# Retimed attention schedule with an earlier weigh step, per-side q/k scratch writes, and the value sum for the field term moved to GpSimd

A Trainium2 kernel in raw Bass, reviewed for correctness before it was run.

## The reference

~~~python
import numpy as np
import jax
import jax.numpy as jnp
def _softmax(x, axis=-1):
    return jax.nn.softmax(x, axis=axis)
def _gelu(x):
    return jax.nn.gelu(x, approximate=True)
def _silu(x):
    return jax.nn.silu(x)
def _sigmoid(x):
    return jax.nn.sigmoid(x)
def _layernorm(x, axis=-1, eps=1e-05):
    m = jnp.mean(x, axis=axis, keepdims=True)
    v = jnp.var(x, axis=axis, keepdims=True)
    return (x - m) / jnp.sqrt(v + eps)
def _scatter_add(tgt, idx, src, axis=0):
    return tgt.at[idx].add(src)
def _segment_sum(src, seg, n):
    return jax.ops.segment_sum(src, seg, n)
kernel_name = 'mk_cond_resid_d2_seqx_r4_f615aa'
def setup_inputs(seed: int=0):
    np.random.seed(seed)
    _w = jnp.asarray
    def _rec_inputs():
        import jax
        import jax.numpy as jnp
        _rk = jax.random.key(seed)
        x = -0.0002928 + 1 * jax.random.normal(jax.random.fold_in(_rk, 1), (4, 512, 256), jnp.float32)
        _lenS = 512 - jax.random.randint(jax.random.fold_in(_rk, 7), (4,), 0, max(1, 512 // 4) + 1, jnp.int32)
        _lenS2 = 512 - jax.random.randint(jax.random.fold_in(_rk, 8), (4,), 0, max(1, 512 // 4) + 1, jnp.int32)
        cond_256 = -0.0209273 + 1.04763 * jax.random.normal(jax.random.fold_in(_rk, 11), (4, 64), jnp.float32)
        return (x, cond_256)
    x, cond_256 = _rec_inputs()
    def _L0_cond_setup():
        import jax, jax.numpy as jnp
        import numpy as np
        B, S, E, H, CD = (4, 256, 256, 16, 64)
        HD = E // H
        FIELD_COHERENCE = 0.7
        COH_THRESHOLD = 0.5
        FIELD_COUPLING = 0.3
        def _layernorm(x, g, b, eps=1e-05):
            mu = x.mean(-1, keepdims=True)
            var = ((x - mu) ** 2).mean(-1, keepdims=True)
            return (x - mu) * jax.lax.rsqrt(var + eps) * g + b
        key = jax.random.key(seed)
        ks = jax.random.split(key, 10)
        s = 0.02
        f32 = jnp.float32
        return {'x': jax.random.normal(ks[0], (B, S, E), f32), 'consciousness_state': jax.random.normal(ks[1], (B, CD), f32), 'Wqkv': jax.random.normal(ks[2], (3 * E, E), f32) * s, 'bqkv': jnp.zeros((3 * E,), f32), 'Wout': jax.random.normal(ks[3], (E, E), f32) * s, 'bout': jnp.zeros((E,), f32), 'Wc1': jax.random.normal(ks[4], (E, E + CD), f32) * s, 'bc1': jnp.zeros((E,), f32), 'Wc2': jax.random.normal(ks[5], (H, E), f32) * s, 'bc2': jnp.zeros((H,), f32), 'We1': jax.random.normal(ks[6], (E, CD), f32) * s, 'be1': jnp.zeros((E,), f32), 'We2': jax.random.normal(ks[7], (E, E), f32) * s, 'be2': jnp.zeros((E,), f32), 'ln_g': jnp.ones((E,), f32), 'ln_b': jnp.zeros((E,), f32)}
    _L0_cond_all = _L0_cond_setup()
    _L0_cond_in = {k: v for k, v in _L0_cond_all.items() if k in ('Wqkv', 'bqkv', 'Wout', 'bout', 'Wc1', 'bc1', 'Wc2', 'bc2', 'We1', 'be1', 'We2', 'be2', 'ln_g', 'ln_b')}
    del _L0_cond_all
    def _L1_cond_setup():
        import jax, jax.numpy as jnp
        import numpy as np
        EPS = 1e-08
        def hamilton(q1, q2):
            w1, x1, y1, z1 = (q1[..., i, :] for i in range(4))
            w2, x2, y2, z2 = (q2[..., i, :] for i in range(4))
            w = w1 * w2 - x1 * x2 - y1 * y2 - z1 * z2
            x = w1 * x2 + x1 * w2 + y1 * z2 - z1 * y2
            y = w1 * y2 - x1 * z2 + y1 * w2 + z1 * x2
            z = w1 * z2 + x1 * y2 - y1 * x2 + z1 * w2
            return jnp.stack([w, x, y, z], axis=-2)
        def _normalize(q):
            return q / jnp.sqrt(jnp.sum(q * q, axis=0, keepdims=True) + EPS)
        key = jax.random.key(seed)
        k1, k2, k3, k4 = jax.random.split(key, 4)
        B, T, d_model = (4, 1024, 256)
        quat_dim = d_model // 4
        x = jax.random.normal(k1, (B, T, d_model), dtype=jnp.float32)
        q_left = jax.random.normal(k2, (4, quat_dim), dtype=jnp.float32)
        q_right = jax.random.normal(k3, (4, quat_dim), dtype=jnp.float32)
        spectral_gate = jax.random.uniform(k4, (1, 1, 1, quat_dim), dtype=jnp.float32)
        return {'x': x, 'q_left': q_left, 'q_right': q_right, 'spectral_gate': spectral_gate}
    _L1_cond_all = _L1_cond_setup()
    _L1_cond_in = {k: v for k, v in _L1_cond_all.items() if k in ('q_right', 'spectral_gate')}
    del _L1_cond_all
    return {'x': x, 'cond_256': cond_256, 'L0_cond_Wqkv': _L0_cond_in['Wqkv'], 'L0_cond_bqkv': _L0_cond_in['bqkv'], 'L0_cond_Wout': _L0_cond_in['Wout'], 'L0_cond_bout': _L0_cond_in['bout'], 'L0_cond_Wc1': _L0_cond_in['Wc1'], 'L0_cond_bc1': _L0_cond_in['bc1'], 'L0_cond_Wc2': _L0_cond_in['Wc2'], 'L0_cond_bc2': _L0_cond_in['bc2'], 'L0_cond_We1': _L0_cond_in['We1'], 'L0_cond_be1': _L0_cond_in['be1'], 'L0_cond_We2': _L0_cond_in['We2'], 'L0_cond_be2': _L0_cond_in['be2'], 'L0_cond_ln_g': _L0_cond_in['ln_g'], 'L0_cond_ln_b': _L0_cond_in['ln_b'], 'L1_cond_q_right': _L1_cond_in['q_right'], 'L1_cond_spectral_gate': _L1_cond_in['spectral_gate']}
def reference(x, cond_256, L0_cond_Wqkv, L0_cond_bqkv, L0_cond_Wout, L0_cond_bout, L0_cond_Wc1, L0_cond_bc1, L0_cond_Wc2, L0_cond_bc2, L0_cond_We1, L0_cond_be1, L0_cond_We2, L0_cond_be2, L0_cond_ln_g, L0_cond_ln_b, L1_cond_q_right, L1_cond_spectral_gate):
    import jax
    import jax.numpy as jnp
    def _L0_cond_ref(x, consciousness_state, Wqkv, bqkv, Wout, bout, Wc1, bc1, Wc2, bc2, We1, be1, We2, be2, ln_g, ln_b):
        import jax, jax.numpy as jnp
        import numpy as np
        B, S, E, H, CD = (4, 256, 256, 16, 64)
        HD = E // H
        FIELD_COHERENCE = 0.7
        COH_THRESHOLD = 0.5
        FIELD_COUPLING = 0.3
        def _layernorm(x, g, b, eps=1e-05):
            mu = x.mean(-1, keepdims=True)
            var = ((x - mu) ** 2).mean(-1, keepdims=True)
            return (x - mu) * jax.lax.rsqrt(var + eps) * g + b
        Bb, Ss, Ee = x.shape
        qkv = (x @ Wqkv.T + bqkv).reshape(Bb, Ss, 3, H, HD).transpose(2, 0, 3, 1, 4)
        q, k, v = (qkv[0], qkv[1], qkv[2])
        attn = jax.nn.softmax(jnp.einsum('bhid,bhjd->bhij', q, k) / jnp.sqrt(jnp.float32(HD)), axis=-1)
        cs_exp = jnp.broadcast_to(consciousness_state[:, None, :], (Bb, Ss, CD))
        comb = jnp.concatenate([x, cs_exp], axis=-1)
        coh = jax.nn.sigmoid(jnp.tanh(comb @ Wc1.T + bc1) @ Wc2.T + bc2).transpose(0, 2, 1)
        mod = attn * coh[..., None]
        mod = mod / (mod.sum(-1, keepdims=True) + 1e-08)
        fp = _layernorm(jax.nn.relu(consciousness_state @ We1.T + be1) @ We2.T + be2, ln_g, ln_b)
        pos = jnp.arange(Ss, dtype=jnp.float32)
        inv = 10000.0 ** jnp.repeat(jnp.arange(0, Ee, 2, dtype=jnp.float32) / Ee, 2)
        pe = jnp.sin(pos[:, None] / inv[None, :])
        fa = jax.nn.softmax(jnp.einsum('be,se->bs', fp, pe), axis=-1)
        fi = FIELD_COUPLING * FIELD_COHERENCE
        mod = (1.0 - fi) * mod + fi * fa[:, None, :, None]
        out = jnp.einsum('bhij,bhjd->bhid', mod, v).transpose(0, 2, 1, 3).reshape(Bb, Ss, Ee)
        return out @ Wout.T + bout
    def _L1_cond_ref(x, q_left, q_right, spectral_gate):
        import jax, jax.numpy as jnp
        import numpy as np
        EPS = 1e-08
        def hamilton(q1, q2):
            w1, x1, y1, z1 = (q1[..., i, :] for i in range(4))
            w2, x2, y2, z2 = (q2[..., i, :] for i in range(4))
            w = w1 * w2 - x1 * x2 - y1 * y2 - z1 * z2
            x = w1 * x2 + x1 * w2 + y1 * z2 - z1 * y2
            y = w1 * y2 - x1 * z2 + y1 * w2 + z1 * x2
            z = w1 * z2 + x1 * y2 - y1 * x2 + z1 * w2
            return jnp.stack([w, x, y, z], axis=-2)
        def _normalize(q):
            return q / jnp.sqrt(jnp.sum(q * q, axis=0, keepdims=True) + EPS)
        B, T, d_model = x.shape
        quat_dim = d_model // 4
        x_quat = x.reshape(B, T, 4, quat_dim)
        x_spectral = jnp.fft.fft(x_quat, axis=1)
        x_filtered = jnp.fft.ifft(x_spectral * spectral_gate, axis=1).real.astype(x.dtype)
        q_left_n = _normalize(q_left)
        q_right_n = _normalize(q_right)
        conj_sign = jnp.array([1.0, -1.0, -1.0, -1.0], dtype=x.dtype)[:, None]
        q_right_conj = q_right_n * conj_sign
        x_right = hamilton(x_filtered, q_right_conj)
        x_rotated = hamilton(q_left_n, x_right)
        return x_rotated.reshape(B, T, d_model)
    x = x + _L0_cond_ref(x, cond_256, L0_cond_Wqkv, L0_cond_bqkv, L0_cond_Wout, L0_cond_bout, L0_cond_Wc1, L0_cond_bc1, L0_cond_Wc2, L0_cond_bc2, L0_cond_We1, L0_cond_be1, L0_cond_We2, L0_cond_be2, L0_cond_ln_g, L0_cond_ln_b)
    x = x + _L1_cond_ref(x, cond_256, L1_cond_q_right, L1_cond_spectral_gate)
    return x
_drawn_inputs = setup_inputs
def setup_inputs(seed=0):
    import zlib
    import numpy as np
    out = dict(_drawn_inputs(seed))
    spreads = {'L0_cond_bqkv': (0.0, 0.1),
     'L0_cond_bout': (0.0, 0.1),
     'L0_cond_bc1': (0.0, 2.0),
     'L0_cond_bc2': (0.0, 2.0),
     'L0_cond_be1': (0.0, 0.1),
     'L0_cond_be2': (0.0, 0.1),
     'L0_cond_ln_g': (1.0, 0.2),
     'L0_cond_ln_b': (0.0, 0.1)}
    factors = {'L0_cond_Wqkv': 4.673, 'L0_cond_Wc1': 64.0, 'L0_cond_Wc2': 64.0}
    for name, (base, spread) in spreads.items():
        noise = np.random.default_rng([zlib.crc32(name.encode()), seed]).standard_normal(out[name].shape)
        drawn = base * np.exp(spread * noise) if base else spread * noise
        out[name] = jnp.asarray(drawn.astype(out[name].dtype))
    for name, factor in factors.items():
        out[name] = (out[name] * factor).astype(out[name].dtype)
    return out
~~~

## The kernel before

This version passed the check below.

Parts that the change does not touch are left out, as marked.

~~~python
from contextlib import ExitStack
import concourse.bass as bass
from concourse import mybir
ALU = mybir.AluOpType
ACT = mybir.ActivationFunctionType
AX_X = mybir.AxisListType.X
F32 = mybir.dt.float32
F32R = mybir.dt.float32r
P = 128
B, S, E = 4, 512, 256
H, HD, CD = 16, 16, 64
KT = E // P
IT = S // P
HG = 4
G = H // HG
GF = HG * HD
VW = 32
FI = 0.3 * 0.7
COH_EPS = 1e-8
LN_EPS = 1e-5
SCALE = float(HD) ** -0.5
STEPS = G * IT * HG
GS = IT * HG
LEAD = 24
RING = 8
CUT = 14
TERMS = 4
ZERO_ROW = TERMS * HD
MAX_ROW = P - 1
FRONT_OWN = [(1, "z"), (9, "max1")]
FRONT_TAIL = [(6, "tokens3"), (8, "back1"), (10, "out0"), (12, "out1")]
REST_OWN = [(16, "field"), (23, "tokens0"), (27, "max2"), (39, "tokens1"), (41, "max3"), (43, "back0"),
            (55, "tokens2")]
THIRDS = {"q0": (17, 18, 20), "k0": (21, 22, 24), "v0": (28, 29, 30), "v1": (32, 33, 34),
          "q1": (44, 45, 46), "k1": (48, 49, 50), "coh0": (52, 53, 54), "coh1": (56, 58, 60)}
REST_NEXT = [(steps[0], name) for name, steps in THIRDS.items()] + [(57, "max0")]
SETUP = ["q0", "k0", "cond", "field_pre", "v0", "v1", "norms", "field_pair"]
SETUP_SMAX = [(2, "field_logits"), (4, "q1"), (8, "k1"), (18, "max0"), (20, "coh0"), (22, "coh1")]
SMAX = 3
class Pass:
    def __init__(self, jobs, before, turn):
# ... lines 42 to 48 left out
    def ahead(self, job):
        n = self.names.index(job)
        return self.order[n - 2] if n >= 2 else None
def jobs_of(b, own_front, tail, own_rest, following):
    jobs = []
    if own_rest:
# ... lines 55 to 62 left out
FIRST = Pass([(0, name, 0) for name in SETUP] + [(0, name, 0) for _, name in SETUP_SMAX] + [(1, name, 0) for _, name in FRONT_OWN], 0, 0)
PER_PASS = len(FRONT_OWN + FRONT_TAIL + REST_OWN + REST_NEXT)
# ... lines 65 to 67 left out
LAST = Pass(jobs_of(B - 1, False, True, True, False), len(FIRST.order), B - 1)
# ... lines 69 to 72 left out
LEFT = [[(1, 0), (-1, 1), (-1, 2), (-1, 3)], [(1, 1), (1, 0), (-1, 3), (1, 2)],
        [(1, 2), (1, 3), (1, 0), (-1, 1)], [(1, 3), (-1, 2), (1, 1), (1, 0)]]
RIGHT = [[(1, 0), (1, 1), (1, 2), (1, 3)], [(-1, 1), (1, 0), (-1, 3), (1, 2)],
# ... lines 76 to 85 left out
def build(nc, x, xT, wqkvT, wc1T, wc2T, we2T, woutT, w64, rows, cols, pe_table, identity, fill, out):
    with ExitStack() as ctx:
        def sb(name, shape, dt=F32):
            return ctx.enter_context(nc.sbuf_tensor(name, shape, dt))
        def sem(name):
            return ctx.enter_context(nc.semaphore(name))
# ... lines 92 to 113 left out
        ez = sb("ez", [P, IT * H])
        coh = sb("coh", [P, IT, H])
        maxima = sb("maxima", [P, 2, GS])
        max_rows = sb("max_rows", [GS, P], F32R)
        probs = sb("probs", [P, RING, S])
        v_new = sb("v_new", [P, IT, E])
        o_raw = sb("o_raw", [P, S])
        den = sb("den", [P, IT, HG])
        rden = sb("rden", [P, IT, HG])
        o_tok = sb("o_tok", [P, IT, E])
        oT = sb("oT", [P, KT, S])
        y = sb("y", [P, IT, E])
        q_all = sb("q_all", [P, 2, 2, 4, CD])
# ... lines 127 to 147 left out
        def bank(name):
            return ctx.enter_context(nc.psum_tensor(name, [P, S], F32))
# ... lines 150 to 155 left out
        scratch = nc.dram_tensor("qk_scratch", (2, 4, P, S), F32, kind="Internal").ap()
        fa_rows = nc.dram_tensor("fa_rows", (B, S), F32, kind="Internal").ap()
        fill_copy = nc.dram_tensor("fill_copy", (1, S), F32, kind="Internal").ap()
# ... lines 159 to 165 left out
        q_hi_done, q_lo_done, qk_written = sem("q_hi_done"), sem("q_lo_done"), sem("qk_written")
        stack_loaded = [sem(f"stack_loaded{g}") for g in range(G)]
        smax_filled, smax_reduced = sem("smax_filled"), sem("smax_reduced")
        max_rows_done, max_loaded = sem("max_rows_done"), sem("max_loaded")
        st_filled, exp_done, av_done, o_raw_done = sem("st_filled"), sem("exp_done"), sem("av_done"), sem("o_raw_done")
        v_new_done, v_ready, v_blank = sem("v_new_done"), sem("v_ready"), sem("v_blank")
        h_ready, z_done, ez_done, coh_done = sem("h_ready"), sem("z_done"), sem("ez_done"), sem("coh_done")
        norm_step, fvec_done, oT_ready = sem("norm_step"), sem("fvec_done"), sem("oT_ready")
        y_done, out_ready, out_stored = sem("y_done"), sem("out_ready"), sem("out_stored")
        now_done, pool_step, field_step = sem("now_done"), sem("pool_step"), sem("field_step")
        hE_done, fstat_done, frstd_done, fpair_done = sem("hE_done"), sem("fstat_done"), sem("frstd_done"), sem("fpair_done")
        fpairT_done, fmax_done, fexp_done, fatt_done = map(
            sem, ("fpairT_done", "fmax_done", "fexp_done", "fatt_done"))
# ... lines 179 to 197 left out
        def _(sp):
            qk_w = wqkvT.rearrange("(k p) n -> p k n", p=P)
            sp.dma_start(w_raw[:, :, 0:2 * E], qk_w[:, :, 0:2 * E]).then_inc(ld_wqk, 16)
            sp.dma_start(col[:, :], cols).then_inc(ld_col, 16)
            sp.dma_start(c64[:, :], w64).then_inc(ld_w64, 16)
            sp.dma_start(w_raw[:, :, 2 * E:3 * E], qk_w[:, :, 2 * E:3 * E]).then_inc(ld_wv, 16)
            sp.dma_start(w_raw[:, :, 3 * E:4 * E],
                         wc1T[0:E, :].rearrange("(k p) n -> p k n", p=P)).then_inc(ld_wv, 16)
            sp.dma_start(we2[:, :, :], we2T.rearrange("(k p) n -> p k n", p=P)).then_inc(ld_we2, 16)
            sp.dma_start(ident[:, :], identity).then_inc(ld_ident, 16)
            sp.dma_start(row[:, :], rows.to_broadcast([P, ROW_END])).then_inc(ld_row, 16)
            def load_x(b):
                wait(sp, x_lo_done, b)
                sp.dma_start(x_raw[:, :, :], xT.rearrange("(k p) (b s) -> b p k s", p=P, b=B)[
                    bass.ds(b, 1)].rearrange("o p k s -> (o p) k s") if not isinstance(b, int) else
                    xT.rearrange("(k p) (b s) -> b p k s", p=P, b=B)[b]).then_inc(ld_x, 16)
            def load_tokens(b):
                wait(sp, y_done, b)
                src = x.rearrange("b (i p) e -> b p i e", p=P)
                src = src[b] if isinstance(b, int) else src[bass.ds(b, 1)].rearrange("o p i e -> (o p) i e")
                sp.dma_start(x_tok[:, :, :], src).then_inc(ld_tok, 16)
            def write_qk(b, half):
                dst = scratch[half].rearrange("n p s -> p n s")
                wait(sp, q_hi_done, 4 * b + 2 * half + 2)
                sp.dma_start(dst[:, 1:3, :], qk_hi[:, :, :].bitcast(F32)).then_inc(qk_written, 16)
                wait(sp, q_lo_done, 4 * b + 2 * half + 2)
                sp.dma_start(dst[:, 0:4:3, :], qk_lo[:, :, :].bitcast(F32)).then_inc(qk_written, 16)
            def read_stack(b, g):
                half, first = g // 2, (g % 2) * HG
                wait(sp, st_filled, STEPS * (b - 1) + GS * (g + 1) if not isinstance(b, int) or b else 0)
                if g % 2 == 0:
                    wait(sp, qk_written, 32 * (2 * b + half + 1))
                src = scratch[half].rearrange("n (r h) s -> r n h s", r=HD)[:, :, first:first + HG]
                dst = stack[:, :, g * HG:(g + 1) * HG, :].bitcast(F32)
                for t, (q_part, k_part) in enumerate(((1, 2), (1, 3), (0, 2), (0, 3))):
                    sp.dma_start(dst[t * HD:(t + 1) * HD],
                                 src[:, q_part:k_part + 1:k_part - q_part]).then_inc(stack_loaded[g], 16)
            def store(b):
                for half in range(2):
                    wait(sp, out_ready, 2 * b + half + 1)
                    dst = out.rearrange("b (i p) e -> b p i e", p=P)
                    dst = dst[b] if isinstance(b, int) else dst[bass.ds(b, 1)].rearrange("o p i e -> (o p) i e")
                    sp.dma_start(dst[:, 2 * half:2 * half + 2, :],
                                 y[:, 2 * half:2 * half + 2, :]).then_inc(out_stored, 16)
            def load_field(b):
                wait(sp, oT_ready, KT * b)
                if isinstance(b, int):
                    sp.wait_ge(fa_written, 16)
                    src = fa_rows[b:b + 1]
                else:
                    src = fa_rows[bass.ds(b, 1)]
                sp.dma_start(fa_now[:, :], src.to_broadcast([P, S])).then_inc(fa_loaded, 16)
            write_qk(0, 0)
            read_stack(0, 0)
# ... lines 252 to 275 left out
            store(B - 1)
            sp.wait_ge(out_stored, 16 * 2 * B)
        @block.gpsimd
        def _(pool):
            count = [0]
            def chain(ins):
                ins.then_inc(pool_step, 1)
                count[0] += 1
                pool.wait_ge(pool_step, count[0])
            def x_low(b):
                wait(pool, x_hi_done, b + 1)
                nc.gpsimd.tensor_tensor(x_lo[:, :, :], x_raw[:, :, :], x_hi[:, :, :].bitcast(F32),
                                        ALU.subtract).then_inc(x_lo_done, 1)
            def values(b, g):
                wait(pool, v_new_done, 2 * (b + 1))
                wait(pool, av_done, IT * (G * (b - 1) + g + 1) if not isinstance(b, int) or b else 0)
                src = v_new[:, :, g * GF:(g + 1) * GF].rearrange("p i (h d) -> p i h d", h=HG)
                part = vals[:, :, g * HG:(g + 1) * HG]
                nc.gpsimd.tensor_tensor(part[:, :, :, 0:HD], src, part[:, :, :, HD:HD + 1]
                                        .to_broadcast([P, IT, HG, HD]), ALU.mult).then_inc(v_ready, 1)
            blank_rows(nc.gpsimd, 1).then_inc(zeros_pool, 1)
            pool.wait_ge(zeros_pool, 1)
            x_low(0)
            pool.wait_ge(x_lo_done, 1)
            for g in range(2, G):
                blank_rows(nc.gpsimd, g).then_inc(zeros_pool, 1)
                pool.wait_ge(zeros_pool, g)
            chain(nc.gpsimd.memset(n_half[:, :], -0.5))
            chain(nc.gpsimd.memset(n_ones[:, :], 1.0))
            pool.wait_ge(ld_w64, 16)
            q_T = c64[:, W64_COND:W64_END].rearrange("d (n c) -> d n c", n=2)
            chain(nc.gpsimd.tensor_tensor(n_sq[:, :, :], q_T, q_T, ALU.mult))
# ... lines 308 to 310 left out
            chain(nc.gpsimd.tensor_tensor(n_ss[:, :], n_ss[:, :], n_half[:, :], ALU.pow))
            pool.wait_ge(ld_ident, 16)
            nc.gpsimd.tensor_tensor(n_diag[:, :, :], ident[0:CD, 0:CD].unsqueeze(1).to_broadcast([CD, 2, CD]),
                                    n_ss[:, :].unsqueeze(2).to_broadcast([CD, 2, CD]), ALU.mult).then_inc(diag_done, 1)
            pool.wait_ge(diag_done, 1)
            nc.gpsimd.memset(vals[:, :, :, :], 0.0).then_inc(v_blank, 1)
            pool.wait_ge(v_blank, 1)
            nc.gpsimd.memset(vals[:, :, :, HD:HD + 1], 1.0).then_inc(v_blank, 1)
            pool.wait_ge(fstat_done, 1)
            nc.gpsimd.tensor_tensor(fstat[:, 4:5], fstat[:, 3:4], n_half[0:B, 0:1], ALU.pow).then_inc(frstd_done, 1)
            pool.wait_ge(frstd_done, 1)
            pool.wait_ge(ld_row, 16)
            q_in = row[:, ROW_Q:ROW_Q + 2 * E].rearrange("p (n c d) -> p n c d", n=2, c=4)
            pool.wait_ge(norms_done, 1)
            chain(nc.gpsimd.tensor_tensor(q_ss[:, 1, :], q_ss[:, 1, :], row[:, ROW_GATE:ROW_GATE + CD], ALU.mult))
            for n in range(2):
                chain(nc.gpsimd.tensor_tensor(q_all[:, 0, n, :, :], q_in[:, n],
                                              q_ss[:, n, :].unsqueeze(1).to_broadcast([P, 4, CD]), ALU.mult))
            chain(nc.gpsimd.tensor_scalar(q_all[:, 1, :, :, :], q_all[:, 0, :, :, :], -1.0, None, ALU.mult))
            pool.wait_ge(w_split, 4)
            for c in range(4):
                for k in range(4):
                    s, n = LEFT[c][k]
                    nc.gpsimd.tensor_copy(left[:, k, c, :], q_all[:, (1 - s) // 2, 0, n, :]).then_inc(pool_step, 1)
                    s, n = RIGHT[k][c]
                    nc.gpsimd.tensor_copy(right[:, k, c, :], q_all[:, (1 - s) // 2, 1, n, :]).then_inc(pool_step, 1)
                    count[0] += 2
            for g in range(G):
                values(0, g)
            pool.wait_ge(pool_step, count[0])
            for k in range(4):
                dst = amap if k == 0 else prod
                chain(nc.gpsimd.tensor_tensor(
                    dst[:, :, :, :], left[:, k].unsqueeze(2).to_broadcast([P, 4, 4, CD]),
                    right[:, k].unsqueeze(1).to_broadcast([P, 4, 4, CD]), ALU.mult))
                if k:
# ... lines 347 to 349 left out
            x_low(1)
            def apply_map(dst, tmp, src, n):
                d4 = dst.rearrange("p i (c d) -> p i c d", c=4)
                t4 = tmp.rearrange("p i (c d) -> p i c d", c=4)
# ... lines 354 to 357 left out
            tmp = prod[:, :, :, :].rearrange("p a b d -> p a (b d)")
            pool.wait_ge(ld_wo, 16)
            for k, (dst, a, s) in enumerate(apply_map(wf[:, :, :], tmp[:, 0:KT], wo[:, :, :], KT)):
                chain(nc.gpsimd.tensor_tensor(dst, a, s, ALU.mult))
                if k in (1, 2):
                    chain(nc.gpsimd.tensor_tensor(wf[:, :, :], wf[:, :, :], tmp[:, 0:KT], ALU.add))
            nc.gpsimd.tensor_tensor(wf[:, :, :], wf[:, :, :], tmp[:, 0:KT], ALU.add).then_inc(wf_done, 1)
            pool.wait_ge(wf_done, 1)
            base = count[0]
            def y_map(b):
                n = [base + 7 * b]
                def link(ins):
                    ins.then_inc(pool_step, 1)
                    n[0] = n[0] + 1
                    pool.wait_ge(pool_step, n[0])
                wait(pool, y_done, b)
                wait(pool, ld_tok, 16 * (b + 1))
                link(nc.gpsimd.tensor_tensor(x_tok[:, :, :], x_tok[:, :, :],
                                             row[:, ROW_BOUT:ROW_BOUT + E].unsqueeze(1).to_broadcast([P, IT, E]),
                                             ALU.add))
                wait(pool, out_stored, 32 * b)
                for k, (dst, a, s) in enumerate(apply_map(y[:, :, :], tmp, x_tok[:, :, :], IT)):
                    link(nc.gpsimd.tensor_tensor(dst, a, s, ALU.mult))
                    if k in (1, 2):
                        link(nc.gpsimd.tensor_tensor(y[:, :, :], y[:, :, :], tmp, ALU.add))
                nc.gpsimd.tensor_tensor(y[:, :, :], y[:, :, :], tmp, ALU.add).then_inc(y_done, 1)
            y_map(0)
            for g in range(G):
                values(1, g)
            with pool.Fori(0, B - 2) as r:
                x_low(r + 2)
                y_map(r + 1)
                for g in range(G):
                    values(r + 2, g)
            y_map(B - 1)
        @block.scalar
        def _(act):
            act.dma_start(x_raw[:, :, :], xT.rearrange("(k p) (b s) -> b p k s", p=P, b=B)[0]).then_inc(ld_x, 16)
            def filled(p, job):
                ps, done = job_bank(p, job)
                wait(act, done, p.uses(job) + 1)
                return ps
            def x_high(b):
                wait(act, ld_x, 16 * (b + 1))
                wait(act, h_ready, KT * b)
                nc.scalar.activation(x_hi[:, :, :], x_raw[:, :, :], ACT.Copy).then_inc(x_hi_done, 1)
            def qk_high(p, b, side, half):
                job = "qk"[side] + str(half)
                ps = filled(p, job)
                wait(act, qk_written, 32 * (2 * b + half))
                m = 2 * side + half
                nc.scalar.activation(qk_hi[:, side, :], ps[:, :], ACT.Identity,
                                     bias=col[:, COL_BQK + m:COL_BQK + m + 1]).then_inc(q_hi_done, 1)
            def max_row(p, b, g):
                ps = filled(p, f"max{g}")
                wait(act, max_loaded, 16 * (G * b + g))
                nc.scalar.activation(max_rows[:, :], ps[0:GS, 0:P], ACT.Copy, scale=-1.0).then_inc(max_rows_done, 1)
                wait(act, max_rows_done, G * b + g + 1)
                wait(act, stack_loaded[g], 64 * (b + 1))
                act.dma_start(stack[MAX_ROW:P, 0, g * HG:(g + 1) * HG, :].bitcast(F32)
                              .rearrange("o h (i p) -> o (h i) p", p=P),
                              max_rows[:, :].bitcast(F32)).then_inc(max_loaded, 16)
            def coherence_hidden(p, b, blk):
                ps = filled(p, f"coh{blk}")
                wait(act, now_done, b + 1)
                nc.scalar.activation(hT[:, blk, :], ps[:, :], ACT.Tanh, bias=now[:, blk:blk + 1]).then_inc(h_ready, 1)
            def coherence_exp(b):
                wait(act, z_done, b + 1)
                nc.scalar.activation(ez[:, :], zz[:, :], ACT.Exp, scale=-1.0).then_inc(ez_done, 1)
            def attention_out(b, g):
                wait(act, av_done, IT * (G * b + g + 1))
                wait(act, norm_step, 3 * (G * b + g))
                nc.scalar.activation(o_raw[:, :], o_ps[:, :], ACT.Copy).then_inc(o_raw_done, 1)
            def exponentials(b, t):
                wait(act, st_filled, STEPS * b + t + 1)
                if t % HG == 0:
                    wait(act, av_done, (STEPS * b + t) // HG - 1 if isinstance(b, int)
                         else (STEPS // HG) * b + t // HG - 1)
                nc.scalar.activation(probs[:, t % RING, :], st_bank(b, t)[:, :], ACT.Exp,
                                     scale=SCALE).then_inc(exp_done, 1)
            def front(p, b, own, tail):
                for t in range(CUT):
                    if own:
                        if t == 9:
                            coherence_exp(b)
                        if t == 10:
                            max_row(p, b, 1)
                    if tail:
                        if t == 4:
                            attention_out(b - 1, 3)
                    if own:
                        exponentials(b, t)
            def rest(p, b, following):
                for t in range(CUT, STEPS):
                    if following:
                        if t == 14:
                            x_high(b + 1)
                        for n in range(4):
                            if t == THIRDS["qk"[n % 2] + str(n // 2)][-1] + 1:
                                qk_high(p, b + 1, n % 2, n // 2)
                        for n in range(KT):
                            if t == THIRDS[f"coh{n}"][-1] + 1:
                                coherence_hidden(p, b + 1, n)
                        if t == 58:
                            max_row(p, b + 1, 0)
                    if t in (20, 36, 52):
                        attention_out(b, t // GS - 1)
                    if t in (28, 42):
                        max_row(p, b, (t + 6) // GS)
                    exponentials(b, t)
            x_high(0)
            act.dma_start(fill_copy, fill).then_inc(ld_fill, 16)
            act.dma_start(wc2[:, :, :], wc2T.rearrange("(k p) n -> p k n", p=P)).then_inc(ld_wc2, 16)
            act.wait_ge(ld_col, 16)
            for side in range(2):
                qk_high(FIRST, 0, side, 0)
            act.wait_ge(ld_fill, 16)
            act.wait_ge(zeros_dve, 1)
            act.wait_ge(zeros_pool, G - 1)
            act.dma_start(stack[MAX_ROW:P, 1].bitcast(F32),
                          fill_copy.unsqueeze(1).to_broadcast([1, H, S])).then_inc(ones_filled, 16)
            act.dma_start(pe_tab[:, :], pe_table).then_inc(ld_pe, 16)
            act.dma_start(wo[:, :, :], woutT.rearrange("(k p) n -> p k n", p=P)).then_inc(ld_wo, 16)
            ps = filled(FIRST, "field_logits")
            act.wait_ge(fmax_done, 1)
            nc.scalar.activation(fexp[:, :], ps[0:B, :], ACT.Exp, bias=fstat[:, 5:6],
                                 accum_out=fstat[:, 6:7]).then_inc(fexp_done, 1)
# ... lines 485 to 497 left out
        def _(dve):
# ... lines 499 to 546 left out
            def attention_back(p, b, blk):
                ps = filled(p, f"back{blk}")
                wait(dve, fvec_done, b + 1)
                wait(dve, fa_loaded, 16 * (b + 1))
                nc.vector.scalar_tensor_tensor(out=oT[:, blk, :], in0=fa_now[:, :], scalar=fvec[:, blk:blk + 1],
                                               in1=ps[:, :], op0=ALU.mult, op1=ALU.add).then_inc(oT_ready, 1)
            def output(p, b, half):
                ps = filled(p, f"out{half}")
                wait(dve, y_done, b + 1)
                nc.vector.tensor_tensor(
                    y[:, 2 * half:2 * half + 2, :], ps[:, :].rearrange("p (i e) -> p i e", i=2),
                    y[:, 2 * half:2 * half + 2, :], ALU.add).then_inc(out_ready, 1)
            def reduce_scores(b, u):
                g, n = u // GS, u % GS
                wait(dve, smax_filled, STEPS * b + u + 1)
                nc.vector.tensor_reduce(maxima[:, g % 2, n:n + 1], smax_ps[smax_bank(u)][:, :], AX_X,
                                        ALU.max).then_inc(smax_reduced, 1)
            def lead(b, t, following):
                u = t + LEAD
# ... lines 566 to 568 left out
                    reduce_scores(b + 1, u - STEPS)
            def front(p, b, own, tail):
                for t in range(CUT):
                    if own:
                        if t == 2:
                            coherence_sum(p, b)
                        if t == 12:
                            coherence(b)
                    if tail:
                        if t == 7:
                            normalise(p, b - 1, 3)
                        if t == 9:
                            attention_back(p, b - 1, 1)
                        if t == 12:
                            output(p, b - 1, 0)
                    if own:
                        lead(b, t, False)
                if tail:
                    output(p, b - 1, 1)
            def rest(p, b, following):
                for t in range(CUT, STEPS):
                    if t == 17:
                        field_out(p, b)
                    if following:
                        if t == 20:
                            condition(b + 1)
                        for n in range(4):
                            if t == THIRDS["qk"[n % 2] + str(n // 2)][-1] + 2:
                                qk_low(p, b + 1, n % 2, n // 2)
                        for n in range(2):
                            if t == THIRDS[f"v{n}"][-1] + 1:
                                values(p, b + 1, n)
                    if t in (24, 40, 56):
                        normalise(p, b, t // GS - 1)
                    if t == 44:
                        attention_back(p, b, 0)
                    lead(b, t, following)
            def split_weights(n, c0, c1, loaded):
                dve.wait_ge(*loaded)
# ... lines 608 to 616 left out
            for blk in range(KT):
                nc.vector.tensor_scalar(percond[:, :, blk], ps[:, blk * B:(blk + 1) * B],
                                        col[:, COL_BC1 + blk:COL_BC1 + blk + 1], None, ALU.add).then_inc(hE_done, 1)
                nc.vector.tensor_scalar(hE[:, blk, :], ps[:, (KT + blk) * B:(KT + blk + 1) * B],
                                        col[:, COL_BE1 + blk:COL_BE1 + blk + 1], 0.0,
                                        ALU.add, ALU.max).then_inc(hE_done, 1)
            dve.wait_ge(hE_done, 4)
            condition(0)
            split_weights(1, 2 * E, 4 * E, (ld_wv, 32))
            steps = [0]
            def chain(ins):
                steps[0] += 1
                ins.then_inc(field_step, 1)
# ... lines 630 to 652 left out
            for u in range(LEAD):
                if u == 3:
                    ps = filled(FIRST, "field_logits")
                    nc.vector.tensor_reduce(fstat[:, 5:6], ps[0:B, :], AX_X, ALU.max, negate=True).then_inc(fmax_done, 1)
                if u == 6:
                    dve.wait_ge(fexp_done, 1)
# ... lines 659 to 671 left out
        def _(pe):
            def claim(p, job):
                ahead = p.ahead(job)
                if ahead:
                    wait(pe, *read_out(*ahead))
                elif p is not FIRST:
                    b = p.order[0][1]
                    for sem_value in (read_out("z", b), read_out("max1", b),
                                      (smax_reduced, STEPS * b + CUT + LEAD + 1)):
                        wait(pe, *sem_value)
                return job_bank(p, job)
            def split_product(out_ap, stat, mov, terms):
                for n in terms:
                    k, (a, c) = n // 3, ((0, 0), (1, 0), (0, 1))[n % 3]
                    ins = nc.tensor.matmul(out_ap, stat(a, k), mov(c, k), start=(n == 0), stop=(n == 3 * KT - 1))
# ... lines 687 to 689 left out
            def third_of(p, b, job, part):
# ... lines 691 to 704 left out
                if part == 2:
                    ins.then_inc(done, 1)
            def project(job):
                for part in range(3):
                    third_of(FIRST, 0, job, part)
            def coherence_out(p, b):
                ps, done = claim(p, "z")
                wait(pe, h_ready, 2 * b + 2)
                for i in range(IT):
                    for k in range(KT):
                        ins = nc.tensor.matmul(ps[:, i * H:(i + 1) * H], hT[:, k, i * P:(i + 1) * P], wc2[:, k, :],
                                               start=(k == 0), stop=(k == KT - 1))
                ins.then_inc(done, 1)
            def maxima_rows(p, b, g):
                ps, done = claim(p, f"max{g}")
                wait(pe, smax_reduced, STEPS * b + GS * (g + 1))
                nc.tensor.transpose(ps[0:GS, 0:P], maxima[:, g % 2, :], ident[:, :]).then_inc(done, 1)
            def field_out(p, b):
                ps, done = claim(p, "field")
                wait(pe, v_new_done, 2 * (b + 1))
                for blk in range(KT):
                    for i in range(IT):
                        ins = nc.tensor.matmul(ps[:, blk:blk + 1], v_new[:, i, blk * P:(blk + 1) * P],
                                               vals[:, i, 0, HD:HD + 1], start=(i == 0), stop=(i == IT - 1))
                ins.then_inc(done, 1)
            def by_tokens(p, b, g):
                ps, done = claim(p, f"tokens{g}")
                wait(pe, o_raw_done, G * b + g + 1)
                for i in range(IT):
                    ins = nc.tensor.transpose(ps[:, i * P:(i + 1) * P], o_raw[:, i * P:(i + 1) * P], ident[:, :])
                ins.then_inc(done, 1)
            def by_features(p, b, blk):
                ps, done = claim(p, f"back{blk}")
                wait(pe, norm_step, 3 * (G * b + 2 * blk + 2))
                for i in range(IT):
                    ins = nc.tensor.transpose(ps[:, i * P:(i + 1) * P], o_tok[:, i, blk * P:(blk + 1) * P], ident[:, :])
                ins.then_inc(done, 1)
            def output(p, b, half, n):
                if n == 0:
                    ps, done = claim(p, f"out{half}")
# ... lines 745 to 751 left out
                if n == 1:
                    ins.then_inc(done, 1)
            def scores_for_max(b, u):
                g, n = u // GS, u % GS
# ... lines 756 to 767 left out
            def scores(b, t):
# ... lines 769 to 771 left out
                if spread(b, t):
                    wait(pe, exp_done, STEPS * b + max(t - 4, STEPS - LEAD))
                    if t < STEPS - LEAD + 5:
                        wait(pe, smax_reduced, STEPS * B)
                else:
                    wait(pe, exp_done, STEPS * b + t - 1)
                nc.tensor.matmul(st_bank(b, t)[:, :], stack[:, 1, h, j * P:(j + 1) * P], stack[:, 0, h, :],
                                 start=True, stop=True).then_inc(st_filled, 1)
            def weigh_values(b, n):
                g, j = n // IT, n % IT
                wait(pe, exp_done, STEPS * b + HG * (n + 1))
                if j == 0:
                    wait(pe, v_ready, G * b + g + 1)
                    wait(pe, o_raw_done, G * b + g)
                for h in range(HG):
                    ins = nc.tensor.matmul(o_ps[h * VW:(h + 1) * VW, :], vals[:, j, g * HG + h, :],
                                           probs[:, (HG * n + h) % RING, :], start=(j == 0), stop=(j == IT - 1))
                ins.then_inc(av_done, 1)
            def front(p, b, own, tail):
                for t in range(CUT):
                    if own:
                        if t == 1:
                            coherence_out(p, b)
                        if t == 9:
                            maxima_rows(p, b, 1)
                    if tail:
                        if t == 6:
                            by_tokens(p, b - 1, 3)
                        if t == 8:
                            by_features(p, b - 1, 1)
                        if t >= 10:
                            output(p, b - 1, (t - 10) // 2, t % 2)
                    if own:
                        lead(b, t, False)
                        scores(b, t)
                    if t % HG == HG - 1:
                        if t > HG and own:
                            weigh_values(b, t // HG - 1)
                        elif t < HG and tail:
                            weigh_values(b - 1, STEPS // HG - 1)
            def rest(p, b, following):
                for t in range(CUT, STEPS):
                    if t == 16:
                        field_out(p, b)
                    if following:
                        for job, steps in THIRDS.items():
                            if t in steps:
                                third_of(p, b + 1, job, steps.index(t))
                        if t == 57:
                            maxima_rows(p, b + 1, 0)
                    if t in (23, 39, 55):
                        by_tokens(p, b, t // GS - 1)
                    if t in (27, 41):
                        maxima_rows(p, b, (t + 7) // GS)
                    if t == 43:
                        by_features(p, b, 0)
                    lead(b, t, following)
                    scores(b, t)
                    if t % HG == HG - 1:
                        weigh_values(b, t // HG - 1)
            pe.wait_ge(w_split, 2)
            project("q0")
            project("k0")
            pe.wait_ge(ld_w64, 16)
            ps, done = claim(FIRST, "cond")
            for n, c0 in enumerate((W64_C1, W64_C1 + P, W64_E1, W64_E1 + P)):
                ins = nc.tensor.matmul(ps[:, n * B:(n + 1) * B], c64[:, c0:c0 + P], c64[:, W64_COND:W64_COND + B],
                                       start=True, stop=True)
            ins.then_inc(done, 1)
            pe.wait_ge(hE_done, 4)
            pe.wait_ge(ld_we2, 16)
            ps, done = claim(FIRST, "field_pre")
            for k in range(KT):
                ins = nc.tensor.matmul(ps[0:B, 0:E], hE[:, k, :], we2[:, k, :], start=(k == 0), stop=(k == KT - 1))
            ins.then_inc(done, 1)
            pe.wait_ge(w_split, 4)
            project("v0")
            project("v1")
            ps, done = claim(FIRST, "norms")
            pe.wait_ge(diag_done, 1)
            nc.tensor.matmul(ps[:, 0:P], n_ones[:, :], n_diag[:, :, :], start=True, stop=True).then_inc(done, 1)
            pe.wait_ge(fpair_done, 1)
            ps, done = claim(FIRST, "field_pair")
            nc.tensor.transpose(ps[:, 0:B], fpair[:, :], ident[0:B, 0:B]).then_inc(done, 1)
            pe.wait_ge(ld_wc2, 16)
            pe.wait_ge(ones_filled, 16)
# ... lines 858 to 879 left out
def kernel(x, cond_256, L0_cond_Wqkv, L0_cond_bqkv, L0_cond_Wout, L0_cond_bout, L0_cond_Wc1, L0_cond_bc1,
# ... lines 881 to 906 left out
    aps = [nc.dram_tensor(name, a.shape, F32, kind="ExternalInput").ap() for name, a in arrays.items()]
    out = nc.dram_tensor("out", (B, S, E), F32, kind="ExternalOutput").ap()
# ... lines 909 to 911 left out
~~~

## The change

The change retunes the hand-written schedule of the fused attention kernel. The front grows to 16 steps, the projection thirds and transposes move to new steps, and each group of four probability tiles is weighed two steps sooner, so output tiles and PSUM jobs spread more evenly. The q and k halves go to the DRAM scratch one side at a time, so the write of q starts before k is ready. GpSimd now adds the four value blocks into `v_sum`, so the field product takes two matmuls instead of eight.

~~~diff
--- before.py
+++ after.py
@@ -22,18 +22,19 @@
 STEPS = G * IT * HG
 GS = IT * HG
 LEAD = 24
 RING = 8
-CUT = 14
+CUT = 16
 TERMS = 4
 ZERO_ROW = TERMS * HD
 MAX_ROW = P - 1
-FRONT_OWN = [(1, "z"), (9, "max1")]
-FRONT_TAIL = [(6, "tokens3"), (8, "back1"), (10, "out0"), (12, "out1")]
-REST_OWN = [(16, "field"), (23, "tokens0"), (27, "max2"), (39, "tokens1"), (41, "max3"), (43, "back0"),
-            (55, "tokens2")]
-THIRDS = {"q0": (17, 18, 20), "k0": (21, 22, 24), "v0": (28, 29, 30), "v1": (32, 33, 34),
-          "q1": (44, 45, 46), "k1": (48, 49, 50), "coh0": (52, 53, 54), "coh1": (56, 58, 60)}
+FRONT_OWN = [(0, "z"), (9, "max1")]
+FRONT_TAIL = [(4, "tokens3"), (7, "back1"), (10, "out0"), (12, "out1")]
+OUT_TILES = (10, 11, 12, 14)
+REST_OWN = [(16, "field"), (21, "tokens0"), (25, "max2"), (37, "tokens1"), (41, "max3"), (43, "back0"),
+            (53, "tokens2")]
+THIRDS = {"q0": (18, 19, 20), "k0": (22, 23, 24), "v0": (26, 27, 28), "v1": (30, 31, 32),
+          "q1": (46, 47, 48), "k1": (50, 51, 52), "coh0": (54, 55, 56), "coh1": (58, 59, 60)}
 REST_NEXT = [(steps[0], name) for name, steps in THIRDS.items()] + [(57, "max0")]
 SETUP = ["q0", "k0", "cond", "field_pre", "v0", "v1", "norms", "field_pair"]
 SETUP_SMAX = [(2, "field_logits"), (4, "q1"), (8, "k1"), (18, "max0"), (20, "coh0"), (22, "coh1")]
 SMAX = 3
@@ -116,8 +117,9 @@
         maxima = sb("maxima", [P, 2, GS])
         max_rows = sb("max_rows", [GS, P], F32R)
         probs = sb("probs", [P, RING, S])
         v_new = sb("v_new", [P, IT, E])
+        v_sum = sb("v_sum", [P, 2, E])
         o_raw = sb("o_raw", [P, S])
         den = sb("den", [P, IT, HG])
         rden = sb("rden", [P, IT, HG])
         o_tok = sb("o_tok", [P, IT, E])
@@ -168,8 +170,9 @@
         smax_filled, smax_reduced = sem("smax_filled"), sem("smax_reduced")
         max_rows_done, max_loaded = sem("max_rows_done"), sem("max_loaded")
         st_filled, exp_done, av_done, o_raw_done = sem("st_filled"), sem("exp_done"), sem("av_done"), sem("o_raw_done")
         v_new_done, v_ready, v_blank = sem("v_new_done"), sem("v_ready"), sem("v_blank")
+        v_pairs_done, v_sum_done = sem("v_pairs_done"), sem("v_sum_done")
         h_ready, z_done, ez_done, coh_done = sem("h_ready"), sem("z_done"), sem("ez_done"), sem("coh_done")
         norm_step, fvec_done, oT_ready = sem("norm_step"), sem("fvec_done"), sem("oT_ready")
         y_done, out_ready, out_stored = sem("y_done"), sem("out_ready"), sem("out_stored")
         now_done, pool_step, field_step = sem("now_done"), sem("pool_step"), sem("field_step")
@@ -217,17 +220,18 @@
                 src = src[b] if isinstance(b, int) else src[bass.ds(b, 1)].rearrange("o p i e -> (o p) i e")
                 sp.dma_start(x_tok[:, :, :], src).then_inc(ld_tok, 16)
             def write_qk(b, half):
                 dst = scratch[half].rearrange("n p s -> p n s")
-                wait(sp, q_hi_done, 4 * b + 2 * half + 2)
-                sp.dma_start(dst[:, 1:3, :], qk_hi[:, :, :].bitcast(F32)).then_inc(qk_written, 16)
-                wait(sp, q_lo_done, 4 * b + 2 * half + 2)
-                sp.dma_start(dst[:, 0:4:3, :], qk_lo[:, :, :].bitcast(F32)).then_inc(qk_written, 16)
+                for side in range(2):
+                    wait(sp, q_hi_done, 4 * b + 2 * half + side + 1)
+                    sp.dma_start(dst[:, 1 + side], qk_hi[:, side].bitcast(F32)).then_inc(qk_written, 16)
+                    wait(sp, q_lo_done, 4 * b + 2 * half + side + 1)
+                    sp.dma_start(dst[:, 3 * side], qk_lo[:, side].bitcast(F32)).then_inc(qk_written, 16)
             def read_stack(b, g):
                 half, first = g // 2, (g % 2) * HG
                 wait(sp, st_filled, STEPS * (b - 1) + GS * (g + 1) if not isinstance(b, int) or b else 0)
                 if g % 2 == 0:
-                    wait(sp, qk_written, 32 * (2 * b + half + 1))
+                    wait(sp, qk_written, 64 * (2 * b + half + 1))
                 src = scratch[half].rearrange("n (r h) s -> r n h s", r=HD)[:, :, first:first + HG]
                 dst = stack[:, :, g * HG:(g + 1) * HG, :].bitcast(F32)
                 for t, (q_part, k_part) in enumerate(((1, 2), (1, 3), (0, 2), (0, 3))):
                     sp.dma_start(dst[t * HD:(t + 1) * HD],
@@ -285,8 +289,14 @@
             def x_low(b):
                 wait(pool, x_hi_done, b + 1)
                 nc.gpsimd.tensor_tensor(x_lo[:, :, :], x_raw[:, :, :], x_hi[:, :, :].bitcast(F32),
                                         ALU.subtract).then_inc(x_lo_done, 1)
+            def sum_values(b):
+                wait(pool, v_new_done, 2 * (b + 1))
+                wait(pool, fvec_done, b)
+                nc.gpsimd.tensor_tensor(v_sum[:, :, :], v_new[:, 0:2], v_new[:, 2:4], ALU.add).then_inc(v_pairs_done, 1)
+                wait(pool, v_pairs_done, b + 1)
+                nc.gpsimd.tensor_tensor(v_sum[:, 0], v_sum[:, 0], v_sum[:, 1], ALU.add).then_inc(v_sum_done, 1)
             def values(b, g):
                 wait(pool, v_new_done, 2 * (b + 1))
                 wait(pool, av_done, IT * (G * (b - 1) + g + 1) if not isinstance(b, int) or b else 0)
                 src = v_new[:, :, g * GF:(g + 1) * GF].rearrange("p i (h d) -> p i h d", h=HG)
@@ -336,8 +346,9 @@
                     nc.gpsimd.tensor_copy(right[:, k, c, :], q_all[:, (1 - s) // 2, 1, n, :]).then_inc(pool_step, 1)
                     count[0] += 2
             for g in range(G):
                 values(0, g)
+            sum_values(0)
             pool.wait_ge(pool_step, count[0])
             for k in range(4):
                 dst = amap if k == 0 else prod
                 chain(nc.gpsimd.tensor_tensor(
@@ -381,13 +392,15 @@
                     if k in (1, 2):
                         link(nc.gpsimd.tensor_tensor(y[:, :, :], y[:, :, :], tmp, ALU.add))
                 nc.gpsimd.tensor_tensor(y[:, :, :], y[:, :, :], tmp, ALU.add).then_inc(y_done, 1)
             y_map(0)
+            sum_values(1)
             for g in range(G):
                 values(1, g)
             with pool.Fori(0, B - 2) as r:
                 x_low(r + 2)
                 y_map(r + 1)
+                sum_values(r + 2)
                 for g in range(G):
                     values(r + 2, g)
             y_map(B - 1)
         @block.scalar
@@ -403,9 +416,9 @@
                 nc.scalar.activation(x_hi[:, :, :], x_raw[:, :, :], ACT.Copy).then_inc(x_hi_done, 1)
             def qk_high(p, b, side, half):
                 job = "qk"[side] + str(half)
                 ps = filled(p, job)
-                wait(act, qk_written, 32 * (2 * b + half))
+                wait(act, qk_written, 64 * (2 * b + half))
                 m = 2 * side + half
                 nc.scalar.activation(qk_hi[:, side, :], ps[:, :], ACT.Identity,
                                      bias=col[:, COL_BQK + m:COL_BQK + m + 1]).then_inc(q_hi_done, 1)
             def max_row(p, b, g):
@@ -437,21 +450,21 @@
                                      scale=SCALE).then_inc(exp_done, 1)
             def front(p, b, own, tail):
                 for t in range(CUT):
                     if own:
-                        if t == 9:
+                        if t == 6:
                             coherence_exp(b)
                         if t == 10:
                             max_row(p, b, 1)
                     if tail:
-                        if t == 4:
+                        if t == 2:
                             attention_out(b - 1, 3)
                     if own:
                         exponentials(b, t)
             def rest(p, b, following):
                 for t in range(CUT, STEPS):
                     if following:
-                        if t == 14:
+                        if t == 16:
                             x_high(b + 1)
                         for n in range(4):
                             if t == THIRDS["qk"[n % 2] + str(n // 2)][-1] + 1:
                                 qk_high(p, b + 1, n % 2, n // 2)
@@ -459,11 +472,11 @@
                             if t == THIRDS[f"coh{n}"][-1] + 1:
                                 coherence_hidden(p, b + 1, n)
                         if t == 58:
                             max_row(p, b + 1, 0)
-                    if t in (20, 36, 52):
+                    if t in (18, 34, 50):
                         attention_out(b, t // GS - 1)
-                    if t in (28, 42):
+                    if t in (26, 42):
                         max_row(p, b, (t + 6) // GS)
                     exponentials(b, t)
             x_high(0)
             act.dma_start(fill_copy, fill).then_inc(ld_fill, 16)
@@ -571,21 +584,19 @@
                 for t in range(CUT):
                     if own:
                         if t == 2:
                             coherence_sum(p, b)
-                        if t == 12:
+                        if t == 8:
                             coherence(b)
                     if tail:
-                        if t == 7:
+                        if t == 5:
                             normalise(p, b - 1, 3)
-                        if t == 9:
+                        if t == 8:
                             attention_back(p, b - 1, 1)
-                        if t == 12:
-                            output(p, b - 1, 0)
+                        if t in (13, 15):
+                            output(p, b - 1, (t - 13) // 2)
                     if own:
                         lead(b, t, False)
-                if tail:
-                    output(p, b - 1, 1)
             def rest(p, b, following):
                 for t in range(CUT, STEPS):
                     if t == 17:
                         field_out(p, b)
@@ -597,9 +608,9 @@
                                 qk_low(p, b + 1, n % 2, n // 2)
                         for n in range(2):
                             if t == THIRDS[f"v{n}"][-1] + 1:
                                 values(p, b + 1, n)
-                    if t in (24, 40, 56):
+                    if t in (22, 38, 54):
                         normalise(p, b, t // GS - 1)
                     if t == 44:
                         attention_back(p, b, 0)
                     lead(b, t, following)
@@ -676,9 +687,9 @@
                     wait(pe, *read_out(*ahead))
                 elif p is not FIRST:
                     b = p.order[0][1]
                     for sem_value in (read_out("z", b), read_out("max1", b),
-                                      (smax_reduced, STEPS * b + CUT + LEAD + 1)):
+                                      (smax_reduced, STEPS * b + CUT + LEAD)):
                         wait(pe, *sem_value)
                 return job_bank(p, job)
             def split_product(out_ap, stat, mov, terms):
                 for n in terms:
@@ -720,13 +731,12 @@
                 wait(pe, smax_reduced, STEPS * b + GS * (g + 1))
                 nc.tensor.transpose(ps[0:GS, 0:P], maxima[:, g % 2, :], ident[:, :]).then_inc(done, 1)
             def field_out(p, b):
                 ps, done = claim(p, "field")
-                wait(pe, v_new_done, 2 * (b + 1))
+                wait(pe, v_sum_done, b + 1)
                 for blk in range(KT):
-                    for i in range(IT):
-                        ins = nc.tensor.matmul(ps[:, blk:blk + 1], v_new[:, i, blk * P:(blk + 1) * P],
-                                               vals[:, i, 0, HD:HD + 1], start=(i == 0), stop=(i == IT - 1))
+                    ins = nc.tensor.matmul(ps[:, blk:blk + 1], v_sum[:, 0, blk * P:(blk + 1) * P],
+                                           vals[:, 0, 0, HD:HD + 1], start=True, stop=True)
                 ins.then_inc(done, 1)
             def by_tokens(p, b, g):
                 ps, done = claim(p, f"tokens{g}")
                 wait(pe, o_raw_done, G * b + g + 1)
@@ -789,23 +799,23 @@
                 ins.then_inc(av_done, 1)
             def front(p, b, own, tail):
                 for t in range(CUT):
                     if own:
-                        if t == 1:
+                        if t == 0:
                             coherence_out(p, b)
                         if t == 9:
                             maxima_rows(p, b, 1)
                     if tail:
-                        if t == 6:
+                        if t == 4:
                             by_tokens(p, b - 1, 3)
-                        if t == 8:
+                        if t == 7:
                             by_features(p, b - 1, 1)
-                        if t >= 10:
-                            output(p, b - 1, (t - 10) // 2, t % 2)
+                        if t in OUT_TILES:
+                            output(p, b - 1, OUT_TILES.index(t) // 2, OUT_TILES.index(t) % 2)
                     if own:
                         lead(b, t, False)
                         scores(b, t)
-                    if t % HG == HG - 1:
+                    if t % HG == 1:
                         if t > HG and own:
                             weigh_values(b, t // HG - 1)
                         elif t < HG and tail:
                             weigh_values(b - 1, STEPS // HG - 1)
@@ -818,17 +828,17 @@
                             if t in steps:
                                 third_of(p, b + 1, job, steps.index(t))
                         if t == 57:
                             maxima_rows(p, b + 1, 0)
-                    if t in (23, 39, 55):
+                    if t in (21, 37, 53):
                         by_tokens(p, b, t // GS - 1)
-                    if t in (27, 41):
+                    if t in (25, 41):
                         maxima_rows(p, b, (t + 7) // GS)
                     if t == 43:
                         by_features(p, b, 0)
                     lead(b, t, following)
                     scores(b, t)
-                    if t % HG == HG - 1:
+                    if t % HG == 1:
                         weigh_values(b, t // HG - 1)
             pe.wait_ge(w_split, 2)
             project("q0")
             project("k0")
~~~

## The check

The check is the build for the chip, then a run in the instruction-level simulator with its race detector on. The run must end, and the outputs must be finite and agree with the reference within bounds. The ways it can end:

A. it passes
B. a data race: two accesses to the same memory (SBUF, PSUM or DRAM) that nothing orders, a PSUM bank conflict among them
C. a semaphore race: a wait that different increments can meet, or an increment or clear that is not ordered with a wait and can change what the wait sees
D. deadlock or hang: instructions wait on each other for ever, whether the build finds the cycle, the simulator stops, or the run times out
E. NaN or inf turns up in an output or on the way
F. wrong values: finite, but they differ from the reference by more than the check allows
G. a read of memory that was never written or still holds another tile's data, or an access out of bounds
H. the build refuses the kernel: no space, an operand or instruction that the hardware rules do not allow, or a check of the builder such as low-precision accumulation
I. the chip stops the program with an error

## The review, before the run

The riskiest area is the new job order, because each PSUM job after the first two of a pass claims its bank by waiting only for the read-out of the job two places earlier.

**Job order and banks.** Sorted by step, a steady pass runs field 16, q0 18, tokens0 21, k0 22, max2 25, v0 26, v1 30, tokens1 37, max3 41, back0 43, q1 46, k1 50, tokens2 53, coh0 54, max0 57, coh1 58. The front follows with z 0, tokens3 4, back1 7, max1 9, out0 10, out1 12. That is still 22 jobs, so bank parity holds from pass to pass.

The tight claims:
- k0 at PE step 22 needs q0's low part, which DVE makes at 20+2 = 22, ahead of its `normalise` and `lead`. DVE reaches 22 after PE's step 21, and ACT's `qk_high` is at 21. It stalls but makes no cycle.
- v0 at 26 against k0's low part at 26, and coh0 at 54 against k1's at 54, close the same way.
- coh1 at 58 needs ACT at 57. out0 at 10 needs DVE at 8. out1 at 12 needs ACT at 10.

**First claims of a pass.** The wait is now `STEPS * b + CUT + LEAD`, which is 40. Reduction u=39 belongs to DVE step 15, after `output(p, b - 1, 1)` in that step. Both output banks have therefore been read before field and q0 take them. PE has filled u=39 by its step 15, so the wait can be met.

**Weigh step.** `t % HG == 1` gives n=0,1,2 at 5,9,13, n=3..14 at 17..61, and n=15 in the tail at 1, so each n occurs once. The wait is `exp_done` of t-1, which the ordinary `scores` already requires. Exponential 4m needs n=m-2, issued at PE step 4m-3, so the eight-slot `probs` ring is safe. In the last pass's spread region this wait is stricter, but the needed exponentials already have their scores.

**o_ps and o_raw.** ACT evacuates at 18, 34, 50 and 2, one step after n=3, 7, 11 and 15. Transposes follow at 21, 37, 53 and 4, and normalisation at 22, 38, 54 and 5. Each next group's `o_raw_done` wait is met.

**q/k scratch.** Four DMAs of 16 make 64 per half, and both visible waits moved from 32 to 64. The side waits `4 * b + 2 * half + side + 1` match the q0, k0, q1, k1 order of increments. Rows 1, 2 for high and 0, 3 for low match the old layout. Overwriting scratch half 0 is ordered after its reads, because ACT waited `stack_loaded[1]` at step 10 before `qk_high` at 21. For half 1 the steps are 42 and 49. A low-part buffer is reused only after ACT's full-count wait, passed on by `q_hi_done`.

**v_sum.** The second add waits `v_pairs_done`, PE waits `v_sum_done`, and the next write waits `fvec_done` of the previous batch. DVE overwrites `v_new` at 29, after its `field_out` at 17, which depends on the finished sum. This also covers batch 0, where the sum follows `values`. Calls for batches 0, 1, 2 and 3 each occur once. GpSimd's wait for field b before sum b+1 needs sum b, not sum b+1.

**Other reuse.** `coherence(b)` at DVE 8 writes `coh` after `normalise(b-1, 3)` at 5. `maxima` is overwritten 15 steps after its transpose. The ones column of `vals` is never rewritten. Output tiles 10, 11, 12, 14 precede reads at 13 and 15.

**Numerics and build.** The sum stays fp32 with a different order. `v_sum` adds 2 KiB per partition and two semaphores. Each field column is a single `start=True` matmul: by the Trainium skill's PSUM page, a start clears the bits of the bank and not the data, so column 0 survives.

The place that deserves the least trust is the reordered claims at 22, 26 and 54, together with the unseen `values` and `qk_low` bodies.

Chances: A 87%, B 4%, C 2%, D 3%, E 0.5%, F 1.5%, G 0.5%, H 1%, I 0.5%.

Forecast: A.

## The result

The version passed the check.

## Which parts matter

Each of these was run through the same check:

- the change without its part at lines 601 to 793 (from `if t in (24, 40, 56):`) of the kernel before: deadlocked ("DeadlockException: Deadlock detected! / simulate(): machine quiescent with 6 timeline(s) still parked — deadlock: /   core 0 I-113: parked on SemWait { wait: SyncWait { sync_type: semaphore, id: 120, ant_name: Some("q_hi_done"), wait_mode: sem_ge_reg, wait_value: None, wait_reg: Some("SP_tmp_110") }, receive_overhead_ns: 0 }")

## Why

**The first claims of a pass.** The one run with a part left out points to this area. It dropped the edits at lines 601 to 793 together: the mid-batch `normalise` steps, the claim count, the new `field_out` and the step of `coherence_out`. It deadlocked. The message names SP parked on `q_hi_done`, one of six parked timelines, and does not name the cause.

The code gives one clear cycle, at the claim count. The first job of a pass after FIRST is field, which PE claims at step 16, before `lead(b, t, following)` of that step. The old count `STEPS * b + CUT + LEAD + 1`, with CUT now 16, is 41 past the base. Count 41 needs the reduction of u=40.

DVE makes that reduction in its own step 16, where `u = t + LEAD`, and there it waits `smax_filled` of 41. If PE's `lead` fills the same u at step t (its body is left out), that fill stands in PE's program after the stopped claim. PE then waits for DVE, and DVE waits for a later PE instruction. ACT gets no scores for tile 16, so no later `q_hi_done` comes and SP parks.

With `CUT + LEAD` the count is 40. Reduction u=39 is DVE's step 15, and its fill is PE's step 15, before the claim. The count is also not too small. `output(p, b - 1, (t - 13) // 2)` at t=15 precedes `lead` in that step, so count 40 proves both output banks were read. A count of 39 would be met after step 14, before the second output was read. That would drop the proof for its bank (not run).

The other three dropped edits show no cycle of their own. With `normalise` at 24, 40 and 56, max2 at 25, back0 at 43 and max0 at 57 still find their read-outs at earlier DVE steps. The job order is the same with z at 0 or 1.

**Weigh step.** At t = 4n + 5 the wait `STEPS * b + HG * (n + 1)` is t - 1, the count that ordinary `scores` already asks for. Exponential 4m needs n = m - 2, which PE issues at step 4m - 3, so the eight slots of `probs` hold.

**q/k scratch.** Each half now has four DMAs of 16, and both full-half waits became 64. Leaving 32 in `read_stack` would let it read before k was written (not run). SP starts a later half only after ACT has waited for the full earlier count, so a full count cannot be made up of later increments.

**v_sum.** The second add waits `v_pairs_done`, PE waits `v_sum_done`, and the next batch's first add waits `fvec_done` of b. Waiting b + 1 instead would be a cycle, because field b needs sum b (not run). The sums use their own semaphores. On `pool_step` they would have shifted the counts that `n = [base + 7 * b]` assumes (not run).

**Not settled.** No run separates the four dropped edits. No run tests the scratch, `v_sum` or weigh edits alone. Most of `third_of` and the bodies of `read_out`, `qk_low` and PE's `lead` are left out.

## On a chip

Nothing shown was run on a chip, so whether the new timing is faster, and whether any PSUM access overlaps there that the simulator's order kept apart, stays open. The Trainium skill's page "PSUM — Partial Sum Buffer" says that two engines on one bank and quadrant at once raise an error and are not arbitrated; by the visible code, semaphores order the accesses.

## The review in hindsight

The forecast was right. The deciding step was on the first claims: "Reduction u=39 belongs to DVE step 15, after `output(p, b - 1, 1)` in that step", followed by "PE has filled u=39 by its step 15, so the wait can be met."

That tested the count from both sides: large enough to prove the banks read, and small enough for PE to reach. The run with lines 601 to 793 dropped, which restores the larger count, deadlocked.

The review gave its least trust to the claims at 22, 26 and 54. No run shown isolates those; the full change passed with them in place, and the run that failed dropped the area holding the first-claim count. It also did not say that one more would have closed a cycle with PE's own later `lead`. That is a matter of emphasis, since its numbers already contained the answer.

## What to carry to other kernels

When a phase boundary moves in a hand-written schedule, recompute every wait derived from it in both directions. The count must be high enough to prove the last reader is done. It must also be low enough that the waiting engine has already issued every instruction of its own that the count depends on. Place the wait and the instruction that feeds it in the same engine's code order, because a count one too high can make an engine wait for its own later work.
